# A change to a kernel

A Trainium2 kernel in Tile. Each change is traced through the code before it is run; then its result is given, and at the end why.

## The inputs

The reference program's inputs, by name, type and shape:

~~~text
x: float32 [4096, 64]
adj: float32 [4096, 4096]
L0_gnn_weight: float32 [64, 64]
L0_gnn_bias: float32 [64]
L1_gnn_W: float32 [64, 64]
L1_gnn_b: float32 [64]
L1_gnn_scale: float32 []
L1_gnn_Wq: float32 [64, 64]
L1_gnn_bq: float32 [64]
L1_gnn_scale_q: float32 []
L1_gnn_Wk: float32 [64, 64]
L1_gnn_bk: float32 [64]
L1_gnn_scale_k: float32 []
L1_gnn_att_bias: float32 []
L1_gnn_att_scale: float32 []
L2_gnn_W1: float32 [64, 64]
L2_gnn_wih1: float32 [192, 64]
L2_gnn_whh1: float32 [192, 64]
L2_gnn_bih1: float32 [192]
L2_gnn_bhh1: float32 [192]
L2_gnn_W2: float32 [64, 64]
L2_gnn_wih2: float32 [192, 64]
L2_gnn_whh2: float32 [192, 64]
L2_gnn_bih2: float32 [192]
L2_gnn_bhh2: float32 [192]
L3_gnn_W: float32 [64, 64]
~~~

## The kernel

This version passes the check below. Parts that the changes do not touch are left out, as marked.

~~~python
import math
from contextlib import ExitStack
import concourse.bass as bass
import concourse.tile as tile
from concourse import mybir
from concourse.masks import make_identity
from concourse._compat import with_exitstack
F32 = mybir.dt.float32
BF16 = mybir.dt.bfloat16
I32 = mybir.dt.int32
AF = mybir.ActivationFunctionType
ALU = mybir.AluOpType
AX = mybir.AxisListType
I16 = mybir.dt.int16
F8 = mybir.dt.float8e4
P = 128
D = 64
NH = 2
CW = 512
MAX_NEIGH = 100.0
OFF = 200.0
E23 = float(2 ** 23)
LN_EPS = 1e-5
NORM_EPS2 = 1e-30
ARTANH_BOUND = 1.0 - 1e-05
TANH_CLAMP = 15.0
DEN_EPS = 1e-10
ARTANH_MAX = math.atanh(0.9999899864196777)
W3 = 3 * (D + 1) + 1
@with_exitstack
def general_kernel(ctx: ExitStack, tc: tile.TileContext, t: dict, out: bass.AP):
    nc = tc.nc
    adjT = t["adjT"]
    N = adjT.shape[0]
    NB = N // P
    HB = NB // NH
    HN = N // NH
    NCH = HN // CW
    const = ctx.enter_context(tc.tile_pool(name="const", bufs=1))
    keep = ctx.enter_context(tc.tile_pool(name="keep", bufs=1))
    adjp = ctx.enter_context(tc.tile_pool(name="adj", bufs=2))
    edge = ctx.enter_context(tc.tile_pool(name="edge", bufs=2))
    feat = ctx.enter_context(tc.tile_pool(name="feat", bufs=2))
    nm = ctx.enter_context(tc.tile_pool(name="nm", bufs=5))
    small = ctx.enter_context(tc.tile_pool(name="small", bufs=16))
    accp = ctx.enter_context(tc.tile_pool(name="acc", bufs=1, space=bass.MemoryType.PSUM))
    wkp = ctx.enter_context(tc.tile_pool(name="wk", bufs=2, space=bass.MemoryType.PSUM))
    def bcast(ap, shape):
        return ap.to_broadcast(shape)
    def load(name, shape, src):
        w = const.tile(shape, F32, name=name)
        nc.scalar.dma_start(w, src)
        return w
    def load_aug(name, w_src, b_src):
        w = const.tile([D + 1, w_src.shape[1]], F32, name=name)
        nc.scalar.dma_start(w[:D, :], w_src)
        nc.scalar.dma_start(w[D:D + 1, :], b_src)
        return w
    def load_scalar(name):
        s = t[name]
        return load(name + "_c", [P, 1],
                    bass.AP(tensor=s.tensor, offset=s.offset, ap=[[0, P], [1, 1]]))
    X = []
    x_nm = t["x"]
    for h in range(NH):
        xh = keep.tile([P, HB, D], F32, name=f"X{h}")
        nc.sync.dma_start(xh, x_nm[:, h * HB:(h + 1) * HB, :])
        X.append(xh)
    ident = const.tile([P, P], F32, name="ident")
    make_identity(nc, ident)
    w0 = load("w0", [D, D], t["L0_w"])
    b0 = load("b0", [D, 1], t["L0_b"])
    w1 = load_aug("w1", t["L1_WT"], t["L1_b"])
    wq = load_aug("wq", t["L1_WqT"], t["L1_bq"])
    wk_ = load_aug("wkk", t["L1_WkT"], t["L1_bk"])
    ggc_w = []
    for i in (1, 2):
        ggc_w.append((load(f"gw{i}", [D, D], t[f"L2_W{i}"]),
                      load_aug(f"wih{i}", t[f"L2_wih{i}T"], t[f"L2_bih{i}"]),
                      load_aug(f"whh{i}", t[f"L2_whh{i}T"], t[f"L2_bhh{i}"])))
    w3 = load("w3", [D, D], t["L3_w"])
    exp_scale = []
    for name in ("L1_scale", "L1_scale_q", "L1_scale_k"):
        e = load_scalar(name)
        nc.scalar.activation(e, e, AF.Exp)
        exp_scale.append(e)
    att_bias = load_scalar("L1_att_bias")
    att_scale = load_scalar("L1_att_scale")
    att_mul = const.tile([P, 1], F32, name="att_mul")
    nc.vector.reciprocal(att_mul, att_scale)
    nc.vector.tensor_scalar(att_mul, att_mul, 2.0, None, op0=ALU.mult)
    att_add = const.tile([P, 1], F32, name="att_add")
    nc.vector.tensor_tensor(att_add, att_mul, att_bias, ALU.add)
    diff = const.tile([P, P], F32, name="diff")
    nc.gpsimd.iota(diff, pattern=[[-1, P]], base=0, channel_multiplier=1,
                   allow_small_or_imprecise_dtypes=True)
    after = const.tile([P, P], F32, name="after")
    nc.vector.tensor_scalar(after, diff, 0.0, None, op0=ALU.is_gt)
    tri = const.tile([P, P], BF16, name="tri")
    nc.vector.scalar_tensor_tensor(tri, ident, -OFF, after, op0=ALU.mult, op1=ALU.add)
    ones = const.tile([P, P], BF16, name="ones")
    nc.vector.memset(ones, 1.0)
    exp_bias = const.tile([P, 1], F32, name="exp_bias")
    nc.vector.memset(exp_bias, (127.0 - OFF) * E23)
    def nm_tile(name="nm", **kw):
        return nm.tile([P, HB, D], F32, tag=kw.pop("tag", "nm"), name=name, **kw)
    def stat(name="st"):
        return small.tile([P, HB], F32, tag="st", name=name)
    def rows(s, w=D):
        return bcast(s[:, :, None], [P, HB, w])
    def sumsq(v, w=D):
        sq = nm_tile("sq")
        nc.vector.tensor_tensor(sq[:, :, :w], v, v, ALU.mult)
        s = stat("ss")
        nc.vector.tensor_reduce(s, sq[:, :, :w], AX.X, ALU.add)
        return s
    def recip(v):
        r = stat("rc")
        nc.vector.reciprocal(r, v)
        return r
    def abs_at_least(v, least):
        a = stat("abs")
        nc.vector.tensor_scalar(a, v, -1.0, least, op0=ALU.mult, op1=ALU.max)
        nc.vector.tensor_tensor(v, v, a, ALU.max)
    def relu_ln(xh, dst):
        m = stat("mean")
        nc.vector.tensor_reduce(m, xh, AX.X, ALU.add)
        nc.vector.tensor_scalar(m, m, 1.0 / D, None, op0=ALU.mult)
        xc = nm_tile("xc")
        nc.vector.tensor_tensor(xc, xh, rows(m), ALU.subtract)
        v = sumsq(xc)
        nc.vector.tensor_scalar(v, v, 1.0 / D, LN_EPS, op0=ALU.mult, op1=ALU.add)
        nc.scalar.activation(v, v, AF.Sqrt)
        nc.vector.scalar_tensor_tensor(dst, xc, 0.0, rows(recip(v)), op0=ALU.max, op1=ALU.mult)
    def to_fm(src, dst):
        for g in range(HB // 8):
            ps = wkp.tile([P, 1024], F32, tag="wk", name="ps_t")
            for j in range(8):
                nc.tensor.transpose(ps[:D, j * P:(j + 1) * P], src[:, g * 8 + j, :], ident)
            nc.scalar.activation(dst[:D, g * 1024:(g + 1) * 1024], ps[:D, :], AF.Copy)
        nc.vector.memset(dst[D:D + 1, :], 1.0)
    def to_pairs(src, dst):
        for g in range(src.shape[1] // 8):
            ps = wkp.tile([P, 1024], F32, tag="wk", name="ps_t")
            for j in range(8):
                nc.tensor.transpose(ps[:, j * P:(j + 1) * P],
                                    src[:, g * 8 + j].rearrange("p t d -> p (t d)"), ident)
            nc.scalar.activation(dst[:, g * 1024:(g + 1) * 1024], ps, AF.Copy)
    def fm_tile(name="fm", **kw):
        return feat.tile([D + 1, HN], F32, tag=kw.pop("tag", "fm"), name=name, **kw)
    def linear(fm, w, k):
        ps = wkp.tile([P, HB, D], F32, tag="wk", name="ps_l")
        for b in range(HB):
            nc.tensor.matmul(ps[:, b, :], fm[:k, b * P:(b + 1) * P], w[:k, :], start=True, stop=True)
        return ps
    def to_nm(src, rows_in, slot, use):
        per = 1024 // slot
        for g in range(HB // per):
            ps = wkp.tile([P, per, slot], F32, tag="wk", name="ps_n")
            for j in range(per):
                b = g * per + j
                nc.tensor.transpose(ps[:, j, :rows_in], src[:rows_in, b * P:(b + 1) * P],
                                    ident[:rows_in, :rows_in])
            use(g * per, per, ps)
    def aggregate(m, lhs, weigh, descending, evac, post):
        pairs = list(range(NB // 2))[::-1] if descending else list(range(NB // 2))
        packed = m == D
        for h in range(NH):
            n_acc = NCH // 2 if packed else NCH
            banks = [accp.tile([P, CW], F32, tag=f"acc{c}", name=f"acc{c}") for c in range(n_acc)]
# ... lines 171 to 174 left out
            def accumulate(i, pair, s, rhs):
                for j in ((1, 0) if descending else (0, 1)):
                    b = 2 * pair + j
                    for c in (2 * s, 2 * s + 1):
                        nc.tensor.matmul(accs[c], lhs(b), rhs(j, c),
                                         start=(i == 0 and j == int(descending)),
                                         stop=(i == NB // 2 - 1 and j == int(not descending)))
            behind = None
            for i, pair in enumerate(pairs):
                a = adjp.tile([P, 2, HN], F32, tag="a", name="a")
# ... lines 185 to 196 left out
    def plain(h, i, pair, s, a):
        return lambda j, c: a[:, j, c * CW:(c + 1) * CW]
    agg = {}
    def evac_copy(m):
        def evac(h, accs):
            agg[h] = feat.tile([D + 2, HN], F32, tag="agg", name="agg", bufs=2)
            if m == D:
                nc.vector.memset(agg[h][D:D + 1, :], 1.0)
            for c in range(NCH):
                cols = slice(c * CW, (c + 1) * CW)
                if c % 2:
                    nc.vector.tensor_copy(agg[h][:m, cols], accs[c])
                else:
                    nc.scalar.activation(agg[h][:m, cols], accs[c], AF.Copy)
        return evac
    S = {}
    def s_tile(layer, h, w=D):
        s = keep.tile([P, HB, D + 2], F32, tag="S", name=f"S{layer}_{h}", bufs=4)
        S[layer, h] = s[:, :, :w]
        return S[layer, h]
    def lhs_of(layer):
        return lambda b: S[layer, b // HB][:, b % HB, :]
    def pre0(h):
        hn = nm_tile("h0")
        relu_ln(X[h], hn)
        fm = fm_tile("h0T")
        to_fm(hn, fm)
        nc.vector.tensor_copy(s_tile(0, h), linear(fm, w0, D))
    later = {}
    def weigh0(h, i, pair, s, a):
        if i == 0 and s == 0:
            later[h] = edge.tile([P, HN], BF16, tag="later", name="later", bufs=1)
        ws = {}
        cols = slice(s * 1024, (s + 1) * 1024)
        for j in (1, 0):
            first = i == 0 and j == 1
            mask = edge.tile([P, 1024], BF16, tag="mask", name="mask", bufs=3)
            nc.vector.tensor_scalar(mask, a[:, j, cols], 0.0, None, op0=ALU.not_equal)
            ps = wkp.tile([P, 1024], F32, tag="wk", name="cnt")
# ... lines 236 to 241 left out
            if first:
                nc.vector.tensor_copy(later[h][:, cols], mask)
            elif i < NB // 2 - 1 or j == 1:
                nc.vector.tensor_tensor(later[h][:, cols], later[h][:, cols], mask, ALU.add)
            e = edge.tile([P, 1024], F32, tag="e1", name="expo")
            nc.scalar.activation(e, ps, AF.Identity, bias=exp_bias, scale=-E23)
            ws[j] = edge.tile([P, 1024], I32, tag="e2", name="w", bufs=4)
            nc.vector.scalar_tensor_tensor(ws[j], e, (128.0 - MAX_NEIGH) * E23, e,
                                           op0=ALU.is_ge, op1=ALU.mult)
        return lambda j, c: ws[j][:, (c % 2) * CW:(c % 2 + 1) * CW].bitcast(F32)
    def evac0(h, accs):
        agg[h] = feat.tile([D + 2, HN], F32, tag="agg", name="agg", bufs=2)
        for c in range(NCH):
            nc.scalar.activation(agg[h][:D, c * CW:(c + 1) * CW], accs[c], AF.Identity, bias=b0)
    def post0(h):
        def add(g, n, ps):
            nc.vector.tensor_tensor(X[h][:, g:g + n, :], X[h][:, g:g + n, :], ps, ALU.add)
        to_nm(agg[h], D, D, add)
        pre1(h)
# ... lines 261 to 276 left out
    def pre1(h):
# ... lines 278 to 281 left out
        s = s_tile(1, h)
        lorentz(fm, w1, exp_scale[0], s, False)
        fm2 = fm_tile("hlT")
        to_fm(s, fm2)
        y = nm_tile("k")
        lorentz(fm2, wk_, exp_scale[2], y, False)
        kT[h] = feat.tile([P, HN // 2], F32, tag="kT", name="kT", bufs=2)
# ... lines 289 to 291 left out
        qT[h] = feat.tile([P, HN], F32, tag="qT", name="qT", bufs=2)
        for g in range(HB // 8):
            ps = wkp.tile([P, 1024], F32, tag="wk", name="ps_t")
# ... lines 295 to 299 left out
    def weigh1(h, i, pair, s, a):
        kb = kT[pair // (HB // 2)][:, (pair % (HB // 2)) * P:(pair % (HB // 2) + 1) * P]
        ws = {}
        for c in (2 * s, 2 * s + 1):
            cols = slice(c * CW, (c + 1) * CW)
            ps = wkp.tile([P, 2, CW], F32, tag="wk", name="score")
# ... lines 306 to 308 left out
            g = edge.tile([P, 2, CW], F32, tag="e1", name="sig")
            nc.scalar.activation(g, ps, AF.Sigmoid, bias=att_add, scale=att_mul)
            w = edge.tile([P, 2, CW], F32, tag="e2", name="att", bufs=4)
            nc.vector.tensor_tensor(w, g, a[:, :, cols], ALU.mult)
            ws[c] = w
        return lambda j, c: ws[c][:, j, :]
    def post1(h):
        sup = nm_tile("sup")
        def take(g, n, ps):
            nc.scalar.activation(sup[:, g:g + n, :], ps, AF.Copy)
# ... lines 319 to 329 left out
    G, GT = {}, {}
    def source2(h, step, g, gT):
        G[step, h], GT[step, h] = g, gT
        to_fm(g, gT)
        nc.vector.tensor_copy(s_tile(2 + step, h), linear(gT, ggc_w[step][0], D))
    def pre2(h):
        g = nm_tile("g0", tag="g0", bufs=2)
        relu_ln(X[h], g)
        source2(h, 0, g, fm_tile("g0T", tag="qT", bufs=2))
    def gates(h, step, dst):
        _, wih, whh = ggc_w[step]
        mT, xT, x = agg[h], GT[step, h], G[step, h]
        for g in range(HB // 4):
            ps = wkp.tile([P, 4, 4 * D], F32, tag="wk", name="gate")
# ... lines 344 to 350 left out
            rz = feat.tile([P, 4, 2 * D], F32, tag="rz", name="rz", bufs=2)
            nc.scalar.activation(rz, ps[:, :, :2 * D], AF.Sigmoid)
            n = feat.tile([P, 4, D], F32, tag="cand", name="cand", bufs=2)
# ... lines 354 to 356 left out
            d = feat.tile([P, 4, D], F32, tag="upd", name="upd", bufs=2)
# ... lines 358 to 361 left out
    def post2a(h):
        g = nm_tile("g1", tag="g1", bufs=2)
        gates(h, 0, g)
        source2(h, 1, g, fm_tile("g1T", tag="kT", bufs=2))
    def post2b(h):
        o = nm_tile("o2")
        gates(h, 1, o)
        nc.vector.tensor_tensor(X[h], X[h], o, ALU.add)
        pre3(h)
    def norm(v):
        s = sumsq(v)
        nc.vector.tensor_scalar(s, s, NORM_EPS2, None, op0=ALU.max)
        nc.scalar.activation(s, s, AF.Sqrt)
        return s
    def artanh(x):
# ... lines 377 to 391 left out
        low = small.tile([P, HB], I32, tag="low", name="low", bufs=2)
# ... lines 393 to 395 left out
    def tanh(x):
        nc.vector.tensor_scalar(x, x, TANH_CLAMP, -TANH_CLAMP, op0=ALU.min, op1=ALU.max)
        nc.scalar.activation(x, x, AF.Tanh)
        return x
    def rescale(v, length, n):
        nc.vector.tensor_tensor(length, length, recip(n), ALU.mult)
        nc.vector.tensor_tensor(v, v, rows(length), ALU.mult)
# ... lines 403 to 428 left out
        def take(g, n, ps):
            nc.scalar.activation(v[:, g:g + n, :], ps[:, :, :D], AF.Copy)
            nc.vector.tensor_copy(den[:, g:g + n], ps[:, :, D])
            nc.vector.tensor_copy(alpha[:, g:g + n], ps[:, :, D + 1])
# ... lines 433 to 462 left out
NQ = 4
QB = 8
CB = 4
ST = 6 * CB
W0 = float(2.0 ** 27)
ARTANH_POLY = (0.12665942141368103, 0.14198115009486945, 0.20001985304354072, 0.3333331767428446, 1.0000000001971052)
class Layout:
    def __init__(self):
        self.n = 0
        self.at = {}
        for name, width in (("w0", 2 * D), ("w1", 2 * D), ("wkq", 4 * D), ("w3", 2 * D), ("b0", D), ("b1", D),
                            ("bkq", 2 * D), ("gb1", 6), ("gb2", 6), ("scales", 5),
                            ("g1", 8 * D), ("g2", 8 * D), ("m1", 5 * D), ("m2", 5 * D)):
            self.at[name] = slice(self.n, self.n + width)
            self.n += width
class Op:
    def __init__(self, e, dur, ins, outs, run, kinds=()):
        self.e, self.dur, self.ins, self.outs, self.run, self.kinds = e, dur, ins, outs, run, kinds
def names(*aps):
    return [a.tensor.name for a in aps if isinstance(a, bass.AP)]
class Weave:
    LAG = dict(P=0.4, D=0.08, A=0.08, G=0.1, S=3.0)
    def __init__(self):
        self.t = dict.fromkeys("PDAGS", 0.0)
        self.at, self.used = {}, {}
        self.banks = {1: [0.0] * 4, 2: [0.0] * 2}
        self.kind = {}
        self.work, self.back, self.width = [], [], 2
        self.late = 0.0
        self.quiet = False
        self.dma = 0.0
        self.busy = False
        self.table = None
        self.tiled = False
    def ready(self, e, ins, outs=(), kinds=()):
        s = 0.0
        for book, keys in ((self.at, ins), (self.used, outs)):
            for k in keys:
                if k in book and book[k][1] != e:
                    s = max(s, book[k][0])
        for k in set(kinds):
            free = sorted(self.banks[k])
            s = max([s] + free[:kinds.count(k)]) if len(free) >= kinds.count(k) else math.inf
        return s
    def book(self, e, dur, ins, outs):
        end = max(self.t[e], self.ready(e, ins, outs)) + dur
        self.t[e] = end
        for k in outs:
            self.at[k] = end + self.LAG[e], e
        for k in ins:
            self.used[k] = max(self.used.get(k, (0.0, e)), (end + 0.1, e))
    def take(self, kind, make):
        free = self.banks[kind]
        while not free:
            self.force()
        free.remove(min(free))
        ps = make()
        self.kind[ps.tensor.name] = kind
        return ps
    def free(self, ps):
        k = ps.tensor.name
        self.banks[self.kind.pop(k)].append(self.used[k][0])
    def land(self, k, dur):
        self.dma = max(self.dma, self.t["P"]) + dur
        self.at[k] = self.dma + 2.4, "S"
    def add(self, gen, back=False):
        piece = [gen, None]
        (self.back if back else self.work).append(piece)
        self.step(piece, None)
    def step(self, piece, result):
        try:
            piece[1] = piece[0].send(result)
        except StopIteration:
            (self.work if piece in self.work else self.back).remove(piece)
    def begin(self, op):
        return max(self.t[op.e], self.ready(op.e, op.ins, op.outs, op.kinds))
    def issue(self, piece):
        op = piece[1]
        self.busy = True
        result = op.run()
        self.busy = False
        self.step(piece, result)
    def pieces(self):
        return self.work[:self.width] + ([] if self.quiet else self.back)
    def fill(self, e, limit):
        again = True
        while again:
            again = False
            for piece in self.pieces():
                op = piece[1]
                if op.e == e and self.begin(op) + op.dur <= limit:
                    self.issue(piece)
                    again = True
                    break
    def wait(self, ins, outs):
        until = self.ready("P", ins, outs)
        while not self.busy and until > self.t["P"] + 0.2:
            self.draw()
            self.t["P"] = min(until, self.t["P"] + 0.4)
    def draw(self, pe=True):
        again = True
        while again:
            again = False
            for piece in self.pieces():
                op = piece[1]
                now, begin = self.t["P"], self.begin(op)
                if op.e == "P":
                    go = pe and begin - 0.0 <= now and self.ready("P", op.ins, op.outs, op.kinds) + 0.2 <= now
                elif op.e in "DA":
                    go = begin + op.dur <= now + self.LAG["P"] + self.late
                else:
                    go = begin <= now + 1.0
                if go:
                    self.issue(piece)
                    again = True
                    break
    def force(self, back=False):
        piece = min(self.work[:self.width] + (self.back if back else []), key=lambda p: self.begin(p[1]))
        self.issue(piece)
        self.draw(False)
    def until(self, key, done):
        while key not in done:
            self.force()
    def finish(self):
        while self.work:
            self.force()
TABLES = {AF.Sigmoid: 0, AF.Tanh: 0, AF.Ln: 1, AF.Exp: 2}
class Engine:
    def __init__(self, weave, e, real, later):
        self.weave, self.e, self.real, self.later = weave, e, real, later
    def cost(self, name, n):
        if self.e == "D":
            return max(0.19, 0.13 + (0.54e-3 if name == "tensor_copy" else 1.09e-3) * n)
        if self.e == "A":
            return 0.2 + 0.9e-3 * n
        return 0.25 + 2.2e-3 * n
    def __getattr__(self, name):
        fn, w = getattr(self.real, name), self.weave
        def call(*args, **kw):
            outs = names(args[0], kw.get("accum_out"))
            ins = names(*args[1:], *(v for k, v in kw.items() if k != "accum_out"))
            n = max(math.prod(a.shape[1:]) for a in args if isinstance(a, bass.AP))
            dur = self.cost(name, n) if name != "dma_start" else 0.1
            if "accum_out" in kw:
                dur += 0.08
            def run():
                more = 0.0
                if name == "activation" and args[2] in TABLES:
                    more = 1.3 if w.table != TABLES[args[2]] else 0.0
                    w.table = TABLES[args[2]]
                w.book(self.e, dur + more, ins, outs)
                if name == "dma_start":
                    for k in outs:
                        w.land(k, 1.4 if "whole" in k else 0.8)
                return fn(*args, **kw)
            if self.later:
                return Op(self.e, dur, ins, outs, run)
            if self.e in "DA":
                w.fill(self.e, w.ready(self.e, ins, outs) + w.late)
            return run()
        return call
@with_exitstack
def fast_kernel(ctx: ExitStack, tc: tile.TileContext, t: dict, out: bass.AP, flag: bass.AP):
    nc = tc.nc
    adjT = t["adjT"]
    N = adjT.shape[0]
    NB = N // P
    L = Layout()
    const = ctx.enter_context(tc.tile_pool(name="fconst", bufs=1))
    b1p = ctx.enter_context(tc.tile_pool(name="fb1", bufs=8))
    b2p = ctx.enter_context(tc.tile_pool(name="fb2", bufs=20))
    b4p = ctx.enter_context(tc.tile_pool(name="fb4", bufs=6))
    small = ctx.enter_context(tc.tile_pool(name="fsmall", bufs=22))
    psp = ctx.enter_context(tc.tile_pool(name="fps", bufs=1, space=bass.MemoryType.PSUM))
    dram = ctx.enter_context(tc.tile_pool(name="fdram", bufs=1, space=bass.MemoryType.DRAM))
    weave = Weave()
    free = weave.free
    def one(name):
        return weave.take(1, lambda: psp.tile([P, CW], F32, tag="one", name=name, bufs=4))
    def two(name):
        return weave.take(2, lambda: psp.tile([P, 2 * CW], F32, tag="two", name=name, bufs=2))
    def bank(kind, name):
        return one(name) if kind == 1 else two(name)[:, :CW]
    def b2(name, shape=(P, QB, D), dtype=F32):
        return b2p.tile(list(shape), dtype, tag="b2", name=name)
    def stat(name, n):
        return small.tile([P, ST], F32, tag="st", name=name)[:, :n]
    V, S_, G_, Y_ = (Engine(weave, e, real, False) for e, real in
                     (("D", nc.vector), ("A", nc.scalar), ("G", nc.gpsimd), ("S", nc.sync)))
    DV, AC, GP, SY = (Engine(weave, x.e, x.real, True) for x in (V, S_, G_, Y_))
    ctx.enter_context(tc.manual_schedule())
    A8 = [[const.tile([P, 2, 2 * CW], F8, name=f"A{q}_{i}") for i in range(NB // 2)] for q in range(NQ)]
    tiles = [(q, b) for q in range(NQ) for b in range(NB)[::-1]]
    def direct(n):
        return n < 2 or n % 8 == 4
    whole, fresh = {}, []
    def load0(n):
        q, b = tiles[n]
        a = adjT[b * P:(b + 1) * P, q * 2 * CW:(q + 1) * 2 * CW]
        if direct(n):
            whole[n] = b4p.tile([P, 2 * CW], F32, tag="b4", name="whole")
            Y_.dma_start(whole[n], a)
        else:
            weave.land(A8[q][b // 2].tensor.name + "odd" * (b % 2), 1.45)
            nc.gpsimd.dma_start(A8[q][b // 2][:, b % 2, :], a)
    def cast0(n):
        q, b = tiles[n]
        a, o = whole.pop(n), A8[q][b // 2][:, b % 2, :]
        if n < 2:
            S_.activation(o[:, :CW], a[:, :CW], AF.Copy, saturate=False)
            V.tensor_copy(o[:, CW:], a[:, CW:], saturate=False)
        else:
            V.tensor_copy(o, a, saturate=False)
        fresh.append(a)
        weave.at[o.tensor.name + "odd" * (b % 2)] = weave.at[o.tensor.name]
    W = const.tile([P, L.at["scales"].stop], F32, name="W")
    x_nm = t["x"]
    xq = {}
    def load_x(q, eng):
        xq[q] = b2(f"x{q}")
        eng.dma_start(xq[q], x_nm[:, q * QB:(q + 1) * QB, :])
    weave.dma = 0.5
    load0(0)
    load_x(3, Y_)
    load0(1)
    load_x(2, Y_)
    load0(2)
    def w(name, a=0, b=None):
        s = L.at[name]
        return W[:, s.start + a:s.stop if b is None else s.start + b]
    ident = const.tile([P, P], F32, name="fident")
    make_identity(nc, ident)
    diff = b2("diff", (P, P))
    nc.gpsimd.iota(diff, pattern=[[-1, P]], base=0, channel_multiplier=1, allow_small_or_imprecise_dtypes=True)
    after = b2("after", (P, P))
    V.tensor_scalar(after, diff, 0.0, None, op0=ALU.is_gt)
    tri = const.tile([P, P], BF16, name="ftri")
    V.scalar_tensor_tensor(tri, ident, -MAX_NEIGH, after, op0=ALU.mult, op1=ALU.add)
    upd = const.tile([P, P], BF16, name="fupd")
    V.tensor_scalar(upd, tri, -1.0, 1.0, op0=ALU.mult, op1=ALU.add)
    es = const.tile([P, 3], F32, name="es")
    att_mul = const.tile([P, 1], F32, name="fatt_mul")
    att_add = const.tile([P, 1], F32, name="fatt_add")
    gate_b = const.tile([P, 4], F32, name="gate_b")
    def constants():
        yield AC.activation(es, w("scales", 0, 3), AF.Exp)
        yield DV.reciprocal(att_mul, w("scales", 4, 5))
        yield DV.tensor_scalar(att_mul, att_mul, 2.0, None, op0=ALU.mult)
        yield DV.tensor_tensor(att_add, att_mul, w("scales", 3, 4), ALU.add)
        for i in (1, 2):
            yield DV.tensor_tensor(gate_b[:, 2 * i - 2:2 * i], w(f"gb{i}", 0, 2), w(f"gb{i}", 3, 5), ALU.add)
    def rows(s, width=D):
        return s[:, :, None].to_broadcast([P, s.shape[1], width])
    def squares(v, dve=False):
        sq = b2("sq")[:, :v.shape[1], :v.shape[2]]
        if dve:
            yield DV.tensor_tensor(sq, v, v, ALU.mult)
        else:
            yield AC.activation(sq, v, AF.Square)
        s = stat("ss", v.shape[1])
        yield DV.tensor_reduce(s, sq, AX.X, ALU.add)
        return s
    def recip(v):
        r = stat("rc", v.shape[1])
        yield DV.reciprocal(r, v)
        return r
    def rsqrt(v):
        n = v.shape[1]
        guess = small.tile([P, ST], I32, tag="st", name="guess")[:, :n]
        yield DV.tensor_scalar(guess, v.bitcast(I32), -0.5, float(0x5f3759df), op0=ALU.mult, op1=ALU.add)
        y = guess.bitcast(F32)
        a, u, z = stat("nt", n), stat("nu", n), stat("ny", n)
        yield DV.tensor_tensor(a, y, y, ALU.mult)
        yield DV.tensor_tensor(u, a, v, ALU.mult)
        yield DV.scalar_tensor_tensor(a, u, -10.0 / 3.0, u, op0=ALU.add, op1=ALU.mult)
        yield DV.scalar_tensor_tensor(y, a, 5.0, y, op0=ALU.add, op1=ALU.mult)
        yield DV.tensor_tensor(a, y, y, ALU.mult)
        yield DV.scalar_tensor_tensor(a, a, -0.5 * (3.0 / 8.0) ** 3, v, op0=ALU.mult, op1=ALU.mult)
        yield DV.scalar_tensor_tensor(z, a, 1.5 * 3.0 / 8.0, y, op0=ALU.add, op1=ALU.mult)
        return z
    def relu_ln(x, dst, dve=False):
        m = stat("mean", x.shape[1])
        yield DV.tensor_reduce(m, x, AX.X, ALU.add)
        xc = b2("xc")[:, :x.shape[1]]
        yield DV.scalar_tensor_tensor(xc, rows(m), -1.0 / D, x, op0=ALU.mult, op1=ALU.add)
        v = yield from squares(xc, dve)
        yield DV.tensor_scalar(v, v, 1.0 / D, LN_EPS, op0=ALU.mult, op1=ALU.add)
        r = yield from rsqrt(v)
        yield DV.scalar_tensor_tensor(dst, xc, 0.0, rows(r), op0=ALU.max, op1=ALU.mult)
    def book_pe(o, lhsT, rhs, passes):
        k, m, n = lhsT.shape[0], math.prod(lhsT.shape[1:]), math.prod(rhs.shape[1:])
        tiled = k < P or m < P
        dur = max(0.42e-3 * n * passes * (0.5 if tiled else 1.0), 0.09)
        if passes > 1 and not tiled:
            dur += 0.05 if passes == 2 else 0.075
        weave.book("P", dur + ((0.18 if passes == 4 else 0.115) if tiled != weave.tiled else 0.0), names(lhsT, rhs), names(o))
        weave.tiled = tiled
    def mm(o, lhsT, rhs, start=True, stop=True):
        weave.wait(names(lhsT, rhs), names(o))
        book_pe(o, lhsT, rhs, 4 if lhsT.dtype == F32 else 1)
        nc.tensor.matmul(o, lhsT, rhs, start=start, stop=stop, skip_group_check=True)
    def turn4(o, src):
        book_pe(o, src, ident, 2)
        nc.tensor.transpose(o, src, ident)
    def PE(ins, run, dur, kinds=()):
        return Op("P", dur, names(*ins), (), run, kinds)
    def like(o, rhs):
        return o if len(rhs.shape) == 2 else o.rearrange("p (j n) -> p j n", n=rhs.shape[2])
    def transpose4(src, kind, dst):
        def run():
            ps = bank(kind, "ps_t")
            for j in range(4):
                turn4(ps[:, j * P:(j + 1) * P], src[:, 2 * j:2 * j + 2, :].rearrange("p t d -> p (t d)"))
            return ps
        ps = yield PE([src], run, 0.6, [kind])
        yield AC.activation(dst, ps, AF.Copy)
        free(ps)
    def linear4(fm, weights, kind):
        def run():
            ps = bank(kind, "ps_l")
            for j in range(4):
                mm(ps[:, j * P:(j + 1) * P], fm[:, j * P:(j + 1) * P], weights)
            return ps
        return (yield PE([fm], run, 0.9, [kind]))
    def flat(v):
        return v.rearrange("p b d -> p (b d)")
    def split3(ps, scale, hm, lo, psum=True, dve=False):
        r = b2("rest")[:, :ps.shape[1]]
        if dve:
            yield DV.tensor_scalar(hm[:, :, :D], ps, scale, None, op0=ALU.mult)
        else:
            yield AC.activation(hm[:, :, :D], ps, AF.Copy, scale=scale)
        yield DV.scalar_tensor_tensor(r, ps, scale, hm[:, :, :D], op0=ALU.mult, op1=ALU.subtract)
        if psum:
            free(ps)
        if dve:
            yield DV.tensor_copy(hm[:, :, D:], r)
        else:
            yield AC.activation(hm[:, :, D:], r, AF.Copy)
        yield DV.tensor_tensor(lo, r, hm[:, :, D:], ALU.subtract)
    HM, LO = {}, {}
    DONE = set()
    def parts(layer, q, c=None):
        key, n = ((layer, q), QB) if c is None else ((layer, q, c), CB)
        HM[key] = b2(f"hm{layer}_{q}", (P, n, 2 * D), BF16)
        LO[key] = b1p.tile([P, n, D], BF16, tag="b1", name=f"lo{layer}_{q}")
        return HM[key], LO[key]
    def source(layer, b):
        key = layer, b // QB, b % QB // CB
        return (key, b % CB) if key in HM else (key[:2], b % QB)
    def blocks(v):
        return v.rearrange("p (b d) -> p b d", d=D)
    def add_hm(acc, layer, b, c, rhs, first, last=False):
        key, i = source(layer, b)
        mm(like(acc[c], rhs), HM[key][:, i, :], rhs, start=first, stop=last)
    def add_lo(acc, layer, b, c, rhs, last):
        key, i = source(layer, b)
        mm(like(acc[c], rhs)[c * D:(c + 1) * D], LO[key][:, i, :], rhs, start=False, stop=last)
    def evac(acc):
        lo, hi = slice(0, D), slice(D, P)
        a, mt = b2("agg", (P, CW)), b2("mt", (P, CW))
        sides = ((lo, hi), (hi, lo))
        for ps, (own, other) in zip(acc, sides):
            yield AC.activation(mt[own, :], ps[other, :], AF.Copy)
        for ps, (own, other) in zip(acc, sides):
            yield DV.tensor_tensor(a[own, :], ps[own, :], mt[own, :], ALU.add)
            free(ps)
        return a
    def to_nm(a, kind):
        def run():
            ps = bank(kind, "ps_n")
            for j in range(4):
                turn4(ps[:, j * P:(j + 1) * P], a[:, j * P:(j + 1) * P])
            return ps
        ps = yield PE([a], run, 0.7, [kind])
        return blocks(ps)
    def a8(q, b):
        v = A8[q][b // 2][:, b % 2, :].rearrange("p (j c n) -> p c j n", c=2, n=P)
        return lambda c: v[:, c]
    def pre0(q, c=None):
        x = xq[q] if c is None else xq[q][:, c * CB:(c + 1) * CB]
        h = b2("h0")[:, :x.shape[1]]
        dve = q > 1
        yield from relu_ln(x, h, dve)
        yield from split3(h, W0, *parts(0, q, c), psum=False, dve=dve)
        DONE.add((0, q) if c is None else (0, q, c))
    ones = const.tile([P, 1], F32, name="fones")
    V.memset(ones, 1.0)
    odd = const.tile([P, 16], F32, name="odd")
    odds = const.tile([P, 1], F32, name="odds")
    V.memset(odds, 0.0)
    V.memset(odd, 0.0)
    lead = [13.0]
    depth = [1]
    def checks():
        todo = [(b, q) for n, (q, b) in enumerate(tiles) if not direct(n)]
        loaded, n = [], 0
        while todo or loaded or fresh:
            while (todo and len(loaded) < depth[0]
                   and not (weave.dma > weave.t["P"] + lead[0] and (loaded or fresh))):
                b, c = todo.pop(0)
                loaded.append(b4p.tile([P, 2 * CW], F32, tag="b4", name="whole"))
                Y_.dma_start(loaded[-1], adjT[b * P:(b + 1) * P, c * 2 * CW:(c + 1) * 2 * CW])
            a, j = (fresh or loaded).pop(0), n % 16
            n += 1
            yield DV.scalar_tensor_tensor(a, a, 0.0, a, op0=ALU.not_equal, op1=ALU.not_equal,
                                          accum_out=odd[:, j:j + 1])
            if j == 15:
                r = stat("odd", 1)
                yield DV.tensor_reduce(r, odd, AX.X, ALU.add)
                yield DV.tensor_tensor(odds, odds, r, ALU.add)
        def run():
            ps = two("flag_ps")
            mm(ps[:1, :1], odds, ones)
            return ps
        ps = yield PE([odds], run, 0.3, [2])
        yield DV.tensor_copy(flag, ps[:1, :1])
        free(ps)
    def stream0():
        cols = [slice(c * CW, (c + 1) * CW) for c in (0, 1)]
        cnt, acc, waiting = [], {}, []
        def turn(q, b):
            n = q * NB + NB - 1 - b
            a = a8(q, b)
            weave.at[A8[q][b // 2].tensor.name] = weave.at[A8[q][b // 2].tensor.name + "odd" * (b % 2)]
            wt = b2("w", (P, 2 * CW), I16)
            for c in (0, 1):
                if b < NB - 1:
                    before = a8(q, b + 1)(c)
                    mm(like(cnt[c], before), upd, before, start=False, stop=False)
                mm(like(cnt[c], a(c)), tri, a(c), start=b == NB - 1, stop=b == 0)
                if c == 0 or b % 2 == 0 or n < 12:
                    S_.activation(wt[:, cols[c]], cnt[c], AF.Relu, scale=-128.0)
                else:
                    V.tensor_scalar(wt[:, cols[c]], cnt[c], -128.0, 0.0, op0=ALU.mult, op1=ALU.max)
            if n + 12 < len(tiles) and not direct(n + 12):
                load0(n + 12)
            if n + 12 < len(tiles) and direct(n + 12):
                load0(n + 12)
            for k in (1, n + 3):
                if k in whole:
                    cast0(k)
            return [wt[:, x].bitcast(BF16) for x in cols]
        def sums():
            if not waiting:
                return
            q, b, w0, w1 = waiting[0]
            if b == NB - 1:
                acc[q] = [one(f"acc{c}") for c in (0, 1)]
            for c in (0, 1):
                add_hm(acc[q], 0, b, c, w0[c], b == NB - 1)
            add_hm(acc[q], 0, b - 1, 0, w1[0], False)
            yield
            add_hm(acc[q], 0, b - 1, 1, w1[1], False)
            for i, wt in enumerate((w0, w1)):
                for c in (0, 1):
                    add_lo(acc[q], 0, b - i, c, wt[c], b - i == 0)
            waiting.pop(0)
            if b == 1:
                weave.add(post0(q, acc.pop(q)))
        def here(item):
            part = source(0, item[1])[0]
            return part in DONE and weave.ready("P", names(LO[part])) <= weave.t["P"]
        for q in range(NQ):
            cnt[:] = [two(f"cnt{c}")[:, :CW] for c in (0, 1)]
            for b in range(1, NB, 2)[::-1]:
                if len(waiting) > 3:
                    weave.until(source(0, waiting[0][1])[0], DONE)
                first = second = iter(())
                if waiting and (len(waiting) > 3 or here(waiting[0])):
                    first = second = sums()
                w0 = turn(q, b)
                weave.draw()
                next(first, None)
                weave.draw()
                w1 = turn(q, b - 1)
                weave.draw()
                next(second, None)
                weave.draw()
                waiting.append((q, b, w0, w1))
                if q == 0 and b in (NB - 1, NB - 3):
                    load_x((b - NB + 3) // 2, S_)
                    weave.add(pre0((b - NB + 3) // 2))
                if q == 0 and b == NB - 3:
                    weave.add(checks(), back=True)
                if q == 0 and b == NB - 9:
                    S_.dma_start(W, t["consts"][:, :L.at["scales"].stop])
                    weave.add(constants())
                if len(waiting) > 2 and here(waiting[0]):
                    for _ in sums():
                        weave.draw()
                if b == NB // 2 + 1:
                    load_x(q, Y_)
                    if q == 0:
                        depth[0] = 2
                    if q == NQ - 1:
                        load1(0)
                        depth[0] = 2
            for x in cnt:
                free(x)
        begin1()
        while waiting:
            for _ in sums():
                weave.draw()
    x_spill = {}
    q_spill = {}
    def post0(q, acc):
        X = xq.pop(q)
        yield DV.tensor_tensor(X, X, w("b0")[:, None, :].to_broadcast([P, QB, D]), ALU.add)
        a = yield from evac(acc)
        ps = blocks((yield from linear4(a, w("w0"), 1)))
        yield DV.tensor_tensor(X, X, ps, ALU.add)
        free(ps)
        yield from pre1(q, X)
    S1, kT = {}, {}
    def lorentz(hs, e):
        n = len(hs) * QB
        tm, ss = stat("tm", n), stat("ss", n)
        for i, h in enumerate(hs):
            part = slice(i * QB, (i + 1) * QB)
            sq = b2("sq")[:, :, :D - 1]
            yield AC.activation(sq, h[:, :, 1:], AF.Square)
            yield AC.activation(tm[:, part], h[:, :, 0], AF.Sigmoid)
            yield DV.tensor_reduce(ss[:, part], sq, AX.X, ALU.add)
            yield DV.tensor_scalar(tm[:, part], tm[:, part], e[i], 0.1, op0=ALU.mult, op1=ALU.add)
        t2, f = stat("t2", n), stat("f", n)
        yield DV.scalar_tensor_tensor(t2, tm, 2.0, tm, op0=ALU.add, op1=ALU.mult)
        yield DV.scalar_tensor_tensor(ss, ss, 1e-8, t2, op0=ALU.max, op1=ALU.mult)
        r = yield from rsqrt(ss)
        yield DV.tensor_tensor(f, t2, r, ALU.mult)
        return tm, f
    def stretch(h, tm, f, o, sign):
        yield DV.tensor_scalar(o[:, :, 0], tm, 1.0, sign, op0=ALU.add, op1=ALU.mult)
        yield DV.tensor_tensor(o[:, :, 1:], h[:, :, 1:], rows(f, D - 1), ALU.mult)
    def pre1(q, X):
        h = b2("h1")
        yield from relu_ln(X, h)
        x_spill[q] = dram.tile([P, QB * D], F32, name=f"xs{q}")
        yield SY.dma_start(x_spill[q], flat(X))
        fm = b2("h1T", (P, CW))
        yield from transpose4(h, 1, fm)
        hs = b2("hs")
        ps = yield from linear4(fm, w("w1"), 1)
        yield DV.tensor_tensor(hs, blocks(ps), w("b1")[:, None, :].to_broadcast([P, QB, D]), ALU.add)
        free(ps)
        S1[q] = b2(f"S1_{q}")
        tm, f = yield from lorentz([hs], [es[:, 0:1]])
        yield from stretch(hs, tm, f, S1[q], 1.0)
        fm = b2("hlT", (P, CW))
        yield from transpose4(S1[q], 1, fm)
        hk, hq = b2("hk"), b2("hq")
        for g in range(2):
            def run():
                ps = one("ps_kq")
                for j in range(2):
                    mm(ps[:, j * 2 * P:(j + 1) * 2 * P], fm[:, (2 * g + j) * P:(2 * g + j + 1) * P], w("wkq"))
                return ps
            ps = yield PE([fm], run, 0.9, [1])
            v = ps.rearrange("p (b t d) -> p b t d", t=2, d=D)
            for i, h in enumerate((hk, hq)):
                yield DV.tensor_tensor(h[:, g * CB:(g + 1) * CB, :], v[:, :, i, :],
                                       w("bkq", i * D, (i + 1) * D)[:, None, :].to_broadcast([P, CB, D]), ALU.add)
            free(ps)
        tm, f = yield from lorentz([hk, hq], [es[:, 2:3], es[:, 1:2]])
        y = b2("k")
        yield from stretch(hk, tm[:, :QB], f[:, :QB], y, 1.0)
        yq = b2("q")
        yield from stretch(hq, tm[:, QB:], f[:, QB:], yq, -1.0)
# ... lines 1031 to 1035 left out
        q_spill[q] = dram.tile([P, CW], F32, name=f"qs{q}")
        yield AC.dma_start(q_spill[q], qT)
    qd = {}
    def load1(q):
        if q < NQ:
            qd[q] = [b2("qd", (P, CW)) for _ in range(2)]
            for c in range(2):
                for half in (slice(0, D), slice(D, P)):
                    Y_.dma_start(qd[q][c][half, :], q_spill[q][c * D:(c + 1) * D, :])
    def weigh(q, i, c):
# ... lines 1046 to 1050 left out
        g = b4p.tile([P, 2, CW], F32, tag="b4", name="sig")
# ... lines 1052 to 1058 left out
    def begin1():
        for c in (0, 1):
            ahead.append(weigh(0, 0, c))
            weave.draw(False)
    def stream1():
        acc, behind = [], []
        def add(c, q, i, gs):
            if i == 0:
                acc.append(one(f"acc{c}"))
            for j in range(2):
                b = 2 * i + j
                mm(acc[c][j * D:(j + 1) * D, :], S1[b // QB][:, b % QB, :], gs[c][:, j, :],
                   start=i == 0, stop=i == NB // 2 - 1)
        def add_behind():
            q, i, gs = behind.pop()
            for c in (0, 1):
                add(c, q, i, gs)
                weave.draw(weave.quiet)
            if i == NB // 2 - 1:
                weave.finish()
                weave.add(post1(q, acc[:], 1 if q < NQ - 1 else 2))
                acc.clear()
        for q in range(NQ):
            for i in range(NB // 2):
# ... lines 1083 to 1086 left out
                gs = ahead[:] if (q, i) == (0, 0) else []
                for c in range(len(gs), 2):
                    gs.append(weigh(q, i, c))
                    weave.draw(c == 1 or weave.quiet)
                if behind:
                    add_behind()
                behind.append((q, i, gs))
                if i == 8:
                    load1(q + 1)
        add_behind()
    X = {}
# ... lines 1098 to 1124 left out
    def spill2(q, step, gT):
        g_spill[step, q] = dram.tile([P, CW], F32, name=f"gs{step}_{q}")
        yield AC.dma_start(g_spill[step, q], gT)
        DONE.add(("spill", step, q))
    state = {}
    def load2(step, q):
        lo, hi = slice(0, D), slice(D, P)
        mx = [b2(f"mx{c}", (P, CW)) for c in (0, 1)]
        xT = b2("xT", (P, CW))
        g = g_spill[step, q]
        Y_.dma_start(mx[0][lo, :], g[lo, :])
        Y_.dma_start(mx[1][hi, :], g[hi, :])
        Y_.dma_start(xT, g)
        state[step, q] = mx, xT
    def sum2(acc, layer, q, bs):
        def wide(stop):
            for b in bs:
                for c in (0, 1):
                    add_hm(acc, layer, b, c, a8(q, b)(c), b == 0, stop and b == NB - 1)
                weave.draw()
        def narrow(stop):
            for b in bs:
                for c in (0, 1):
                    add_lo(acc, layer, b, c, a8(q, b)(c), stop and b == NB - 1)
                weave.draw(False)
        if weave.tiled and bs[0]:
            narrow(False)
            wide(True)
        else:
            wide(False)
            narrow(True)
        weave.draw()
    def layer2(step, post):
        layer = 2 + step
        pieces = [range(k * QB, (k + 1) * QB) for k in range(NQ)]
        accs = {}
        for k, bs in enumerate(pieces[:-1]):
            weave.until((layer, k), DONE)
            for q in (0, 1):
# ... lines 1164 to 1167 left out
        for q in range(NQ):
# ... lines 1169 to 1174 left out
            if step and q == NQ - 1:
                weave.quiet = True
            take2(q, step, accs.pop(q))
            weave.add(post(q))
    def take2(q, step, acc):
        lo, hi = slice(0, D), slice(D, P)
        mx = state[step, q][0]
        mt = b2("mt", (P, CW))
        for c, (own, other) in enumerate(((lo, hi), (hi, lo))):
            S_.activation(mt[other, :], acc[c][own, :], AF.Copy)
        for c, (own, other) in enumerate(((lo, hi), (hi, lo))):
            V.tensor_tensor(mx[c][other, :], acc[c][other, :], mt[other, :], ALU.add)
            free(acc[c])
    gate_w = []
    def load_gates(step):
        g, m = b2(f"g{step}", (P, 8 * D)), b2(f"m{step}", (P, 5 * D))
        gate_w.append(g)
        Y_.dma_start(g, t["consts"][:, L.at[f"g{step + 1}"]])
        Y_.dma_start(m, t["consts"][:, L.at[f"m{step + 1}"]])
        def run():
            ps = two("ps_g")
            mm(ps[:, :3 * D], m[:, :2 * D], m[:, 2 * D:])
            return ps
        ps = yield PE([m], run, 0.4, [2])
        for c, half in enumerate((slice(D, P), slice(0, D))):
            o = g[half, 4 * c * D:(4 * c + 4) * D]
            yield AC.activation(o[:, :2 * D], ps[half, :2 * D], AF.Copy)
# ... lines 1202 to 1204 left out
    def gates(q, step):
        lo, hi = slice(0, D), slice(D, P)
        mx, xT = state.pop((step, q))
        gw, gb = gate_w[step], w(f"gb{step + 1}")
        rz, ih = [None], [None]
        assert ("gates", step) in DONE
        def gate(ps, half, i):
            if ps[0] is None:
                ps[0] = two("rz" if ps is rz else "ih")
            o = ps[0][:, half * CW:(half + 1) * CW]
            for c in (0, 1):
                k = (4 * c + i) * D
                mm(o[lo if c == 0 else hi, :], gw[:, k:k + D], mx[c])
# ... lines 1218 to 1234 left out
    def post2a(q):
        x = yield from gates(q, 0)
        yield AC.activation(x, x, AF.Relu)
        ps = yield from to_nm(x, 1 if q < NQ - 1 else 2)
        yield from split3(ps, 1.0, *parts(3, q))
        DONE.add((3, q))
        yield from spill2(q, 1, x)
# ... lines 1242 to 1245 left out
        def run():
            ps = bank(kind, "ps_o")
            for j in range(4):
                turn4(ps[:, j * P:(j + 1) * P], o[:, j * P:(j + 1) * P])
            return ps
# ... lines 1251 to 1254 left out
    def lengths(s):
        yield DV.tensor_scalar(s, s, NORM_EPS2, None, op0=ALU.max)
        r = yield from rsqrt(s)
        n = stat("norm", s.shape[1])
        yield DV.tensor_tensor(n, s, r, ALU.mult)
        return n, r
    tab = const.tile([P, 1], F32, name="tab")
    V.memset(tab, 0.5)
    void = const.tile([P, 1], F32, name="void")
    def preload(func):
        yield AC.activation(void, tab, func)
    def artanh2(x, between=()):
# ... lines 1267 to 1275 left out
        low = small.tile([P, ST], I32, tag="st", name="flow")[:, :nb]
# ... lines 1277 to 1288 left out
    def pre3(q, kind):
# ... lines 1290 to 1297 left out
        ss = stat("ss", 2 * QB)
        for i, v in enumerate((hn, mx)):
            sq = b2("sq")
            yield AC.activation(sq, v, AF.Square)
# ... lines 1302 to 1319 left out
        for c in range(2):
# ... lines 1321 to 1324 left out
            S3[q, c] = b2(f"S3_{q}_{c}", (P, CB, W3), BF16)
            vs.append((v, S3[q, c]))
            nc.gpsimd.memset(S3[q, c][:, :, 3 * e:], 1.0)
        for v, s in vs:
# ... lines 1329 to 1338 left out
    def sum3(u, place, lo, hi):
# ... lines 1340 to 1343 left out
        for d in range(CB):
            o = v[0][:, d, :W3] if len(v) == 1 else v[d // 2][:, d % 2, :W3]
            cols = slice((u % 2) * CW + d * P, (u % 2) * CW + (d + 1) * P)
            for b in range(lo, hi):
# ... lines 1348 to 1351 left out
    def layer3():
# ... lines 1353 to 1355 left out
        for k in range(2):
            for place, u in enumerate(sets[0]):
                weave.until((4, k), DONE)
                sum3(u, place, k * QB, k * QB + QB)
                if k:
                    early[u] = take3(u)
        for lo, hi in ((0, 1), (1, 2), (2, 3), (3, 4)):
            for place, u in enumerate(sets[1]):
                weave.until((4, lo), DONE)
                sum3(u, place, lo * QB, hi * QB)
# ... lines 1366 to 1368 left out
        while weave.back and weave.back[0][1].e == "D":
            weave.issue(weave.back[0])
        for place, u in enumerate(sets[0]):
            sum3(u, place, half, NB)
            summed(u, take3(u, early.pop(u)))
        for place, u in enumerate((6, 7)):
            sum3(u, place, 0, NB)
            summed(u, take3(u), alone=True)
# ... lines 1377 to 1382 left out
    def summed(u, parts3, alone=False):
        group.append((u, parts3))
        if alone or len(group) == 3:
            weave.add(post3(group[:]))
            group.clear()
    out_nm = out
    def take3(u, more=None):
# ... lines 1390 to 1392 left out
        at = 0
        for ps in dst.pop(u)[1]:
            k = ps.shape[1]
            o = n65[:, at:at + k, :]
# ... lines 1397 to 1406 left out
    def post3(parts3):
        nb = CB * len(parts3)
        sgn, den, ss = stat("sgn", nb), stat("den", nb), stat("ss", 2 * nb)
        part = [slice(i * CB, (i + 1) * CB) for i in range(len(parts3))]
        vs = [n65[:, :, :D] for u, (n65, al) in parts3]
        for h, v, (u, (n65, al)) in zip(part, vs, parts3):
# ... lines 1413 to 1428 left out
        def between():
            yield DV.tensor_tensor(ratio, n[:, nb:], r[:, :nb], ALU.mult)
            for h, v in zip(part, vs):
                yield DV.scalar_tensor_tensor(v, v, 0.0, rows(r[:, nb:][:, h]), op0=ALU.max, op1=ALU.mult)
# ... lines 1433 to 1442 left out
    for n in range(3, 12):
        if n < 12 or not direct(n):
            load0(n)
    cast0(0)
# ... lines 1447 to 1458 left out
def pack_consts(given):
    import numpy as np
    L = Layout()
    c = np.zeros((P, L.n), np.float32)
    def put(name, a, r=0, col=0):
        a = np.asarray(a, np.float32)
        s = L.at[name].start + col
        c[r:r + a.shape[0], s:s + a.shape[1]] = a
    def diag(name, a):
        put(name, a)
        put(name, a, D, a.shape[1])
    diag("w0", given("L0_gnn_weight"))
    diag("w1", given("L1_gnn_W").T)
    diag("wkq", np.concatenate([given("L1_gnn_Wk").T, given("L1_gnn_Wq").T], 1))
    diag("w3", given("L3_gnn_W"))
    put("b1", np.broadcast_to(given("L1_gnn_b"), (P, D)))
    put("bkq", np.broadcast_to(np.concatenate([given("L1_gnn_bk"), given("L1_gnn_bq")]), (P, 2 * D)))
    put("b0", np.broadcast_to(given("L0_gnn_bias"), (P, D)))
    for i, name in enumerate(("scale", "scale_q", "scale_k", "att_bias", "att_scale")):
        put("scales", np.broadcast_to(given("L1_gnn_" + name).reshape(1, 1), (P, 1)), 0, i)
    for i in (1, 2):
        wt = given(f"L2_gnn_W{i}").T
        ih, hh = given(f"L2_gnn_wih{i}").T, given(f"L2_gnn_whh{i}").T
        put(f"m{i}", np.concatenate([wt, wt, ih], 1))
        for par in range(2):
            for g in range(3):
                put(f"g{i}", hh[:, g * D:(g + 1) * D], par * D, (4 * par + g) * D)
        for j, name in enumerate(("bih", "bhh")):
            for g in range(3):
                b = given(f"L2_gnn_{name}{i}")[g * D:(g + 1) * D]
                put(f"gb{i}", np.concatenate([b, b]).reshape(P, 1), 0, 3 * j + g)
    return c
def kernel(**inputs):
# ... lines 1492 to 1494 left out
    def given(name):
        return np.asarray(inputs[name])
    def row(name):
        return given(name).reshape(1, -1)
    def transposed(name):
        return np.ascontiguousarray(given(name).T)
# ... lines 1501 to 1517 left out
    for name, a in host.items():
        arrays[f"in_{name}"] = np.ascontiguousarray(a)
        aps[name] = nc.dram_tensor(f"in_{name}", a.shape, mybir.dt.from_np(a.dtype), kind="ExternalInput").ap()
    out = nc.dram_tensor("out_x", host["x"].shape, F32, kind="ExternalOutput").ap()
    with tile.TileContext(nc) as tc:
        with tc.tile_pool(name="flag", bufs=1) as flagp:
            flag = flagp.tile([1, 1], I32, name="flag")
# ... lines 1525 to 1530 left out
~~~

## The check

Each version is built for the chip and then run in the instruction-level simulator with its race detector on. The run must end, and the outputs must be finite and agree with the reference within bounds. A version can fail by a data race, a semaphore race, a deadlock, NaN or inf, wrong values, a read of memory that it has not written, or a refusal by the build. The simulator fills memory that was never written with NaN and refuses most reads of bytes that still belong to an earlier tile. Tile gives a tile its slot at its first write; tiles of one tag take their slots in the order in which the code first writes them, while other ready work may be reordered; a deadlock over slots is found when the kernel is built. The race detector takes semaphore waits and drains, with what follows from them, as order. Queue order serves between TensorE's matmuls and transposes, except in the row-tile case below; on another engine it does not order a compute instruction's write after an earlier compute instruction's read, whatever the distance. It also counts as data races, when nothing orders them, two engines on one PSUM bank and 32-partition quadrant, reads included; two matmuls from different row tiles of one tiling mode into one bank and quadrant; and two Pool instructions in which different Q7 cores both read or both write the same 16 partitions, the cores being counted from each operand's start partition. A wait on an engine's compute instruction covers its earlier compute instructions. Most reads of SBUF or PSUM bytes last written under another tensor's name are refused, padding included.

## Change 1, to the kernel above

~~~diff
--- before.py
+++ after.py
@@ -654,7 +654,7 @@
     A8 = [[const.tile([P, 2, 2 * CW], F8, name=f"A{q}_{i}") for i in range(NB // 2)] for q in range(NQ)]
     tiles = [(q, b) for q in range(NQ) for b in range(NB)[::-1]]
     def direct(n):
-        return n < 2 or n % 8 == 4
+        return n < 2 or n % 4 == 0
     whole, fresh = {}, []
     def load0(n):
         q, b = tiles[n]
~~~

### Trace

1. The diff has one hunk. `direct(n)` changes from `n < 2 or n % 8 == 4` to `n < 2 or n % 4 == 0`. It decides which of the adjacency tiles go through an F32 `whole` tile (pool `fb4`, tag `b4`, bufs=6) instead of the casting DMA from GpSimd. It also changes the `todo` list of `checks()`.

2. Sizes: `NQ*2*CW` = 4096 columns, so NB = 32 and `tiles` has 128 entries. Direct tiles were 0, 1, 4, 12, 20, ... They are now 0, 1, 4, 8, 12, 16, ..., 124: 33 of them instead of 18. A `b4` tile is [128, 1024] F32, 4 KiB per partition, and the pool size is unchanged, so SBUF space does not grow.

3. Is every direct tile cast before use? `for k in (1, n + 3)` runs each turn. Turn 0 casts 1, turn 1 casts 4, turn 5 casts 8, turn 9 casts 12, and turn 121 casts 124. Tile 0 is cast by `cast0(0)`. Setup loads 3..11, and turn 0 loads 12. Turn 112 loads 124, the last direct tile; the guard `n + 12 < len(tiles)` stops the loads from turn 116 on. Every write of A8 precedes its matmul, and Tile supplies the waits. No unwritten read here.

4. Are the operands legal? `V.tensor_copy(o, a, saturate=False)` from F32 SBUF to F8 SBUF is the instruction already used for tile 4. The Trainium skill's DMA page says a casting DMA must be issued from GpSimd; direct tiles use `Y_.dma_start` F32 to F32, so no cast is asked of HWDGE. This closes.

5. Does the model bookkeeping find its keys? `turn` reads `A8...name + "odd" * (b % 2)`. For n % 4 == 0, b = 31 - n % 32 is odd, and `cast0` sets that key. It closes.

6. Does `checks` still count to 128? `todo` has 95 entries, direct gives 33, and the sum is 128, so the last `j == 15` reduction happens. The columns of `odd` are all covered.

7. How many `b4` slots are live? A direct tile is first written at turn n-12, cast at turn n-3, then put in `fresh`, and its last access is the check on VectorE. Under `manual_schedule` these accesses keep code order. A seventh live tile would wait on a check that is issued behind it.

8. First trips. Setup writes 0, 1, 4, 8: four live. Turn 0 writes 12: five. Casting does not release a tile, since the check overwrites `a` later. `checks()` is added only after turn 3. Turn 4 writes 16: 0, 1, 4, 8, 12, 16 are six, exactly full if no check has issued. Before the change this point held 0, 1, 4, 12, four tiles.

9. Turn 8 writes 20: its load waits until at least one check has issued. Turn 12 writes 24 with 16 and 20 uncast, and 0, 1, 4, 8, 12 in `fresh`: at least two checks are needed, more if `loaded` holds one. By turn 16, three. Does anything force them? `checks` is in `back`; `pieces()` lists `work[:2]` first, `load0` consults nothing about free slots, and `force()` defaults to `back=False`. No line closes this count.

10. VectorE time early: a check is modelled at 0.13 + 1.09e-3*1024 + 0.08 = about 1.33 us. Each `pre0` call has several operations of 0.41 or 0.69 us plus `rsqrt`, roughly 5 to 8 us, over the four quarters, and goes first. A turn is about 1.45 us, so checks get only the gaps. It is possible, not sure, that two fit by turn 12.

11. Middle trip. At turn m (m % 4 == 0) the uncast tiles are m+4, m+8, m+12: three instead of at most two. `depth[0] = 2` after b == 17 lets `loaded` reach two while a `fresh` tile is pending in the yielded operation. 3 + 2 + 1 = 6: full. A second `fresh` tile waiting makes seven. During quarters 1 to 3, `post0` and `pre1` occupy VectorE ahead of the checks, and a new `fresh` tile comes each fourth turn. The guard `weave.dma > weave.t["P"] + lead[0]` limits `loaded` only while DMA is far ahead; it does not look at slots.

12. Last trip: after turn 112 no `whole` is added, so `sig` tiles in `begin1` meet fewer uncast tiles. The pressure lies earlier.

13. Data races: slot reuse carries Tile's waits, and GpSimd and SP writes go to different A8 halves. No unordered pair appears.

14. Weighing: values, operands and counts hold. The unclosed place is the six-slot tag `b4`, full by count at turn 4 and again with `depth` 2, with releases left to low-priority checks. The forecast is a slot deadlock found at build; a pass would need checks to keep pace at every fourth turn.

Verdict before the run: it deadlocks (chance of passing: 37 in 100).

### Result

The version deadlocked.

~~~text
DeadlockException: Deadlock detected!
Tile whole_363 (needed by I-364, InstDMACopy from kernel.py::617) is waiting for a slot of tag 'b4' of pool 'fb4' (bufs=6); all of that tag's slots are held by whole_146, whole_150, whole_182, whole_187, whole_207, whole_281.
If the tiles on a line above must be live at the same time, raise bufs= for their tag or give some of them another tag.
  line 1522, in kernel: with tile.TileContext(nc) as tc:
~~~

## Trying a fix

Steps 8 and 9 found this fault. `whole_363` needs a seventh slot of tag `b4` in `fb4` (bufs=6). The six holders `whole_146` to `whole_281` fit the direct tiles 0, 1, 4, 8, 12 and 16, so `whole_363` is tile 20 and no check was issued before it.

~~~diff
--- before.py
+++ after.py
@@ -657,8 +657,12 @@
         return n < 2 or n % 4 == 0
     whole, fresh = {}, []
+    held = [0]
     def load0(n):
         q, b = tiles[n]
         a = adjT[b * P:(b + 1) * P, q * 2 * CW:(q + 1) * 2 * CW]
         if direct(n):
+            while held[0] > 5:
+                weave.issue(weave.back[0])
+            held[0] += 1
             whole[n] = b4p.tile([P, 2 * CW], F32, tag="b4", name="whole")
             Y_.dma_start(whole[n], a)
@@ -859,7 +863,8 @@
         loaded, n = [], 0
         while todo or loaded or fresh:
-            while (todo and len(loaded) < depth[0]
+            while (todo and len(loaded) < depth[0] and (held[0] < 5 or not (loaded or fresh))
                    and not (weave.dma > weave.t["P"] + lead[0] and (loaded or fresh))):
                 b, c = todo.pop(0)
+                held[0] += 1
                 loaded.append(b4p.tile([P, 2 * CW], F32, tag="b4", name="whole"))
                 Y_.dma_start(loaded[-1], adjT[b * P:(b + 1) * P, c * 2 * CW:(c + 1) * 2 * CW])
@@ -868,4 +873,5 @@
             yield DV.scalar_tensor_tensor(a, a, 0.0, a, op0=ALU.not_equal, op1=ALU.not_equal,
                                           accum_out=odd[:, j:j + 1])
+            held[0] -= 1
             if j == 15:
                 r = stat("odd", 1)
@@ -961,4 +967,6 @@
             for x in cnt:
                 free(x)
+        while held[0] > 2:
+            weave.issue(weave.back[0])
         begin1()
         while waiting:
~~~

`held` counts each `whole` tile until its check is emitted. `load0` now issues checks before a seventh tile, and `checks` loads no extra tile at five held. Before `begin1` the count falls to two, leaving four slots for `sig`. At most three tiles are uncast, so both loops end. The added SBUF is zero; one more buffer would bring about 207 KiB near 211. The remaining risk is that the moved VectorE work shifts the tight `b2`, `st` or PSUM order. Chance of passing: 74 in 100.

The patched version passed the check.

The pass confirms that issuing checks before a seventh `whole` tile frees the slots; the patched version was not run on a chip. It cures the fault and keeps `n % 4 == 0`, but gives up the free placing of some VectorE checks. "At most three tiles are uncast" is false early: four are, in setup and in turn 0. No run tested the cap in `checks()` or the drain before `begin1()` alone.

## Why change 1 failed

The deciding rule is that Tile frees a slot only after the tile's last access, and under `manual_schedule` that access keeps its place in the order in which the build emits the instructions of its engine. It follows from the message together with that order.

Before the change, the direct tiles written by turn 8 were only 0, 1, 4, 12 and 20. The seventh direct tile, 36, came at turn 24, so the background checks had far more turns in which to release one.

On a chip. The build stops while the instructions are being ordered, so no program exists and nothing reaches a chip.

The trace in hindsight. The forecast was right and by the real cause. Steps 7 to 9 decided it. Step 13 is false in "GpSimd and SP writes go to different A8 halves": the SP DMA writes `whole[n]`, and direct halves of A8 are written by VectorE or ScalarE in `cast0`. Step 12 is false if "no `whole` is added" means tiles of the tag, since `checks()` keeps writing them. Step 10's timing was an estimate; the result settles that the checks came too late. Step 11's second pressure, three uncast tiles plus `depth` 2, was not reached by the failing build. The patched version keeps the three uncast tiles and passes with `held` limiting both writers of `whole`, so the run does not show whether that stretch would have failed by itself.

To carry over. When a change makes more tiles take slots of one tag under a manual schedule, count the tiles of that tag first written before the last access of the oldest one, including accesses left to background work, and compare with `bufs`.
